# A change to a kernel

A Trainium2 kernel in raw Bass. Each change is traced through the code before it is run; then its result is given, and at the end why.

## The inputs

The reference program's inputs, by name, type and shape:

~~~text
x: float32 [64, 32, 256]
ctx_1024: float32 [64, 257, 256]
mask_Bx1xSxS2_bf0: bool [64, 1, 32, 257]
L0_xattn_q_w: float32 [256, 256]
L0_xattn_q_b: float32 [256]
L0_xattn_k_w: float32 [256, 256]
L0_xattn_k_b: float32 [256]
L0_xattn_v_w: float32 [256, 256]
L0_xattn_v_b: float32 [256]
L0_xattn_o_w: float32 [256, 256]
L0_xattn_o_b: float32 [256]
L0_attn_Wq: float32 [256, 256]
L0_attn_bq: float32 [256]
L0_attn_Wk: float32 [256, 256]
L0_attn_bk: float32 [256]
L0_attn_Wv: float32 [256, 256]
L0_attn_bv: float32 [256]
L0_attn_Wo: float32 [256, 256]
L0_attn_bo: float32 [256]
L0_ffn_weight: float8_e4m3fn [256, 256]
L0_ffn_weight_scale: float32 []
L0_ffn_bias: float32 [256]
L1_xattn_w_q: float32 [256, 256]
L1_xattn_b_q: float32 [256]
L1_xattn_w_k: float32 [256, 256]
L1_xattn_b_k: float32 [256]
L1_xattn_w_v: float32 [256, 256]
L1_xattn_b_v: float32 [256]
L1_xattn_w_o: float32 [256, 256]
L1_xattn_b_o: float32 [256]
L1_attn_gate_w1: float32 [256, 64]
L1_attn_gate_b1: float32 [64]
L1_attn_gate_w2: float32 [64, 32]
L1_attn_gate_b2: float32 [32]
L1_attn_U_w: float32 [256, 32]
L1_attn_V_w: float32 [256, 32]
L1_attn_conv_w: float32 [256, 3]
L1_attn_out_w: float32 [32, 256]
L1_attn_out_b: float32 [256]
L1_ffn_router_w: float32 [256, 8]
L1_ffn_router_b: float32 [8]
L1_ffn_sw1: float32 [256, 512]
L1_ffn_sb1: float32 [512]
L1_ffn_sw2: float32 [512, 256]
L1_ffn_sb2: float32 [256]
L1_ffn_rw1: float32 [8, 256, 512]
L1_ffn_rb1: float32 [8, 512]
L1_ffn_rw2: float32 [8, 512, 256]
L1_ffn_rb2: float32 [8, 256]
~~~

## The kernel

This version passes the check below. Parts that the changes do not touch are left out, as marked.

~~~python
from contextlib import ExitStack
import numpy as np
import concourse.bass as bass
from concourse import mybir
F32 = mybir.dt.float32
F32R = mybir.dt.float32r
BF16 = mybir.dt.bfloat16
I32 = mybir.dt.int32
U8 = mybir.dt.uint8
FP8 = mybir.dt.float8e4
ALU = mybir.AluOpType
ACT = mybir.ActivationFunctionType
AX = mybir.AxisListType
B, S, D = 64, 32, 256
SK = 257
SP = SK + SK % 2
P = 128
NT = B * S // P
BT = P // S
H, DH = 16, 16
G = H // BT
L = BT
KC = D // P
U = 4
R, GH = 32, 64
E, HID = 8, 512
EX = E + 1
HM = HID // P
TG = 4
EPS = 1e-5
MASKED = -1e30
CAUSAL = -1e9
def build(nc, a):
    with ExitStack() as ctx:
        def sb(name, shape, dt=F32):
            return ctx.enter_context(nc.sbuf_tensor(name, shape, dt))
        def sem(name):
            return ctx.enter_context(nc.semaphore(name))
        class Scratch(ExitStack):
            def __call__(self, name, shape, dt=F32):
                return self.enter_context(nc.sbuf_tensor(name, shape, dt))
        psum = ctx.enter_context(nc.psum_tensor("psum", [P, 8, 512], F32))
        x = sb("x", [P, NT, D])
        ln_mv = sb("ln_mv", [P, NT, 2])
        ln_rstd = sb("ln_rstd", [P, NT])
# ... lines 46 to 55 left out
        x_stats = sem("x_stats")
# ... lines 57 to 59 left out
        def hold(eng, semaphore, count):
            if eng not in passed:
                passed[eng] = sem(f"passed_{len(passed)}")
            eng.wait_ge(semaphore, count)
            eng.sem_inc(passed[eng], 1)
        def link(dve, ins, n=1):
            ins.then_inc(chain, 1)
            chained[0] += 1
            dve.wait_ge(chain, chained[0])
        layers = ["xattn0", "attn0", "ffn0", "xattn1", "mix1", "moe1"]
        var_ready, sqrt_ready, rstd_ready = sem("var_ready"), sem("sqrt_ready"), sem("rstd_ready")
        def dve_variance(dve):
            mean, var, tmp = ln_mv[:, :, 0], ln_mv[:, :, 1], ln_tmp[:, 0, :]
            link(dve, nc.vector.tensor_tensor(tmp, bn_out[:, :, 1], bn_out[:, :, 4], ALU.subtract))
            link(dve, nc.vector.tensor_tensor(mean, bn_out[:, :, 1], bn_out[:, :, 4], ALU.add))
            link(dve, nc.vector.tensor_scalar(mean, mean, 0.5, None, ALU.mult))
            link(dve, nc.vector.scalar_tensor_tensor(out=tmp, in0=tmp, scalar=0.25, in1=tmp, op0=ALU.mult, op1=ALU.mult))
            link(dve, nc.vector.tensor_tensor(var, bn_out[:, :, 2], bn_out[:, :, 5], ALU.add))
            nc.vector.scalar_tensor_tensor(out=var, in0=var, scalar=1.0 / D, in1=tmp, op0=ALU.mult,
                                           op1=ALU.add).then_inc(var_ready, 1)
        def act_sqrt(act, n):
            act.wait_ge(var_ready, layers.index(n) + 1)
            nc.scalar.activation(ln_tmp[:, 0, :], ln_mv[:, :, 1], ACT.Sqrt, bias=eps[:, 0:1]).then_inc(sqrt_ready, 1)
        def dve_rstd(dve, n):
            dve.wait_ge(sqrt_ready, layers.index(n) + 1)
            r, s = ln_rstd[:, :], ln_tmp[:, 1, :]
            link(dve, nc.vector.reciprocal(r, ln_tmp[:, 0, :]))
            link(dve, nc.vector.scalar_tensor_tensor(out=s, in0=ln_mv[:, :, 1], scalar=eps[:, 0:1], in1=r,
                                                     op0=ALU.add, op1=ALU.mult))
            link(dve, nc.vector.tensor_tensor(s, s, r, ALU.mult))
            link(dve, nc.vector.tensor_scalar(s, s, -0.5, 1.5, ALU.mult, ALU.add))
            ins = nc.vector.tensor_tensor(r, r, s, ALU.mult)
            ins.then_inc(rstd_ready, 1)
            dve.wait_ge(rstd_ready, layers.index(n) + 1)
        def dve_normalise(t, out):
            return nc.vector.tensor_scalar(out, x[:, t, :], ln_mv[:, t, 0:1], ln_rstd[:, bass.ds(t, 1)],
                                           ALU.subtract, ALU.mult)
        class Small:
            def __init__(self, name, cross):
                self.name, self.cross = name, cross
# ... lines 100 to 105 left out
        sm = {s: sem(f"small_{s}") for s in (
            "norm_ready", "xT_done", "xT_ready", "biased", "qk_done", "v_done", "v_ready", "rope_parts", "rope_ready", "qkT_done",
            "qbd_ready", "kT_ready", "scores_done", "max_ready", "shifted", "exp_ready", "sum_ready", "rinv_ready", "pT_done",
            "pT_ready", "pv_done", "heads_ready", "oT_done", "oT_ready", "out_done", "x_biased", "x_updated", "stats_ready")}
# ... lines 110 to 119 left out
        def bank(u, k):
            return psum[:, 2 * u + k, :]
        def steps(eng, step):
            for s in range(U):
                step(lambda d: (s - d, (s - d) % U), lambda d: s - d >= 0)
            with eng.Fori(1, NT // U) as i:
                for u in range(U):
                    step(lambda d: (U * i + u - d, (u - d) % U), lambda d: True)
            for s in range(NT, NT + U):
                step(lambda d: (s - d, (s - d) % U), lambda d: s - d < NT)
# ... lines 130 to 137 left out
            def scores(u, r):
                nc.tensor.matmul(bank(u, r)[:, 0:D], ident_b[:], causal_b[:].unsqueeze(1).broadcast_to([P, D // S, S]),
                                 start=True, stop=False, skip_group_check=True)
                for k in range(KC):
                    for b in range(BT):
                        j = k * BT + b
                        mm = nc.tensor.matmul(bank(u, r)[:, j * S:(j + 1) * S], sm_qbd[64 * r:64 * r + 64, u, k, b, :],
                                              sm_kT[64 * r:64 * r + 64, u, k, b * S:(b + 1) * S],
                                              start=False, stop=(j == KC * BT - 1), skip_group_check=True)
                return mm
# ... lines 148 to 258 left out
        def spread_heads(copy, src, dst):
            for r in range(2):
                for rb in range(2):
                    v = src[64 * rb:64 * rb + 64, 0:D].rearrange("p (bb j r q) -> p r bb j q", bb=BT // 2, j=L // 2, r=2)[:, r]
                    w = dst[64 * r:64 * r + 64].rearrange("p j (bb rb) q -> p rb bb j q", rb=2)[:, rb]
                    ins = copy(w, v)
            return ins
        def small_vector(dve, c):
# ... lines 267 to 271 left out
            def step(n, live):
# ... lines 273 to 287 left out
                if live(1):
# ... lines 289 to 303 left out
                    dve.wait_ge(sm["rope_parts"], 3 * (first + t + 1))
                    nc.vector.tensor_tensor(qk, cs3, sn3, ALU.add).then_inc(sm["rope_ready"], 1)
                if live(4):
                    t, u = n(4)
                    dve.wait_ge(sm["out_done"], first + t + 1)
                    dve.wait_ge(sm["x_biased"], first + t + 1)
                    nc.vector.tensor_tensor(x[:, t, :], bank(u, 1)[:, 0:D], x[:, t, :], ALU.add).then_inc(sm["x_updated"], 1)
                if live(4):
                    t, u = n(4)
# ... lines 313 to 319 left out
                if live(2):
# ... lines 321 to 323 left out
                    top = sm_max[:, u, :].rearrange("p (r j) -> p r j", r=2)
                    nc.vector.tensor_reduce(top, sc, AX.X, ALU.max).then_inc(sm["max_ready"], 1)
                    dve.wait_ge(sm["max_ready"], first + t + 1)
                    nc.vector.tensor_tensor(sm_p[:, u, :, :].rearrange("p (r j) s -> p r j s", r=2), sc,
                                            top.unsqueeze(3).broadcast_to([P, 2, BT * G // 2, S]),
                                            ALU.subtract).then_inc(sm["shifted"], 1)
            steps(dve, step)
            dve.wait_ge(sm["stats_ready"], 1 + first + NT)
        def spread_queries(eng, dst, src):
            return eng.tensor_tensor(
                dst.rearrange("p b (l q) -> p b l q", l=L),
                src.rearrange("p (b q) -> p b q", b=BT).unsqueeze(2).broadcast_to([P, BT, L, S]),
                head_scale[:].unsqueeze(1).unsqueeze(3).broadcast_to([P, BT, L, S]), ALU.mult)
        def pick_heads(src, rinv, dst):
            for l in range(L):
                q = slice(S * l, S * l + S)
                v = src[q].rearrange("p k (j l d) -> p l (k j) d", l=L, d=DH)[:, l]
                r = rinv[q].unsqueeze(2).broadcast_to([S, rinv.shape[1], DH])
                o = dst[q]
                if len(o.shape) == 4:
                    v, r = (z.rearrange("p (g b) d -> p g b d", g=G) for z in (v, r))
                ins = nc.vector.tensor_tensor(o, v, r, ALU.mult)
            return ins
        def row_stats(dve, t, updated, count, stats):
            hold(dve, updated, count)
            nc.vector.bn_stats(bn_out[:, t, :], x[:, t, :]).then_inc(stats, 1)
        def pool_bias(pool, norm_ready, x_biased, bias_ready, b_o, before=0):
            pool.wait_ge(bias_ready, 1)
            with pool.Fori(0, NT) as t:
                pool.wait_ge(norm_ready, before + t + 1)
                nc.gpsimd.tensor_tensor(x[:, t, :], x[:, t, :], b_o, ALU.add).then_inc(x_biased, 1)
        f8_bias = sb("f8_bias", [P, D])
        f8_ws = sb("f8_ws", [P, 1])
        f8_bits = sb("f8_bits", [P, KC * D], U8)
        f8_w = sb("f8_w", [P, KC, D], BF16)
        f8 = {s: sem(f"ffn0_{s}") for s in (
            "weights_loaded", "w_ready", "norm_ready", "amax_ready", "scale_ready", "inv_ready", "scaled", "exponent_ready",
            "magic_ready", "added", "q_ready", "total_ready", "qT_done", "qT_ready", "out_done", "x_biased", "x_updated",
            "stats_ready")}
        def ffn_weights(dve):
            dve.wait_ge(f8["weights_loaded"], 16 * 3)
            link(dve, nc.vector.tensor_copy(f8_int[:], f8_bits[:]))
            link(dve, nc.vector.tensor_scalar(f8_mag[:], f8_int[:], 127, None, ALU.bitwise_and))
            link(dve, nc.vector.tensor_scalar(f8_high[:], f8_mag[:], 120.0, None, ALU.is_ge))
            link(dve, nc.vector.scalar_tensor_tensor(out=f8_byte[:], in0=f8_high[:], scalar=-8.0, in1=f8_int[:],
                                                     op0=ALU.mult, op1=ALU.add))
            nc.vector.scalar_tensor_tensor(out=f8_w[:].rearrange("p k n -> p (k n)"), in0=f8_high[:], scalar=1.0,
                                           in1=f8_byte[:].bitcast(FP8), op0=ALU.add, op1=ALU.mult).then_inc(f8["w_ready"], 1)
        def ffn_vector(dve):
            dve_rstd(dve, "ffn0")
            with dve.Fori(0, NT // U) as i:
                n = lambda u: U * i + u + 1
                hold(dve, f8["stats_ready"], 1 + U * i)
                for u in range(U):
                    dve_normalise(U * i + u, f8_xn[:, u, :]).then_inc(f8["norm_ready"], 1)
                for u in range(U):
                    dve.wait_ge(f8["norm_ready"], n(u))
                    nc.vector.tensor_reduce(f8_amax[:, u:u + 1], f8_xn[:, u, :], AX.X, ALU.max,
                                            apply_absolute_value=True).then_inc(f8["amax_ready"], 1)
                dve.wait_ge(f8["amax_ready"], n(U - 1))
                nc.vector.tensor_scalar(f8_scale[:], f8_amax[:], 1e-12, 1.0 / 448.0, ALU.max, ALU.mult).then_inc(f8["scale_ready"], 1)
                dve.wait_ge(f8["scale_ready"], i + 1)
                nc.vector.reciprocal(f8_inv[:], f8_scale[:]).then_inc(f8["inv_ready"], 1)
                nc.vector.tensor_scalar(f8_total[:], f8_scale[:], f8_ws[:, 0:1], None, ALU.mult).then_inc(f8["total_ready"], 1)
                dve.wait_ge(f8["inv_ready"], i + 1)
                for u in range(U):
                    nc.vector.tensor_scalar(f8_xn[:, u, :], f8_xn[:, u, :], f8_inv[:, u:u + 1], None,
                                            ALU.mult).then_inc(f8["scaled"], 1)
                for u in range(U):
                    dve.wait_ge(f8["scaled"], n(u))
                    nc.vector.tensor_scalar(f8_magic[:, u, :].bitcast(I32), f8_xn[:, u, :].bitcast(I32), 0x7F800000, None,
                                            ALU.bitwise_and).then_inc(f8["exponent_ready"], 1)
                for u in range(U):
                    dve.wait_ge(f8["exponent_ready"], n(u))
                    nc.vector.tensor_scalar(f8_magic[:, u, :], f8_magic[:, u, :], 2.0 ** -6, 1.5 * 2.0 ** 20, ALU.max,
                                            ALU.mult).then_inc(f8["magic_ready"], 1)
                for u in range(U):
                    dve.wait_ge(f8["magic_ready"], n(u))
                    nc.vector.tensor_tensor(f8_xn[:, u, :], f8_xn[:, u, :], f8_magic[:, u, :], ALU.add).then_inc(f8["added"], 1)
                for u in range(U):
                    dve.wait_ge(f8["added"], n(u))
                    nc.vector.tensor_tensor(f8_q[:, u, :], f8_xn[:, u, :], f8_magic[:, u, :], ALU.subtract).then_inc(f8["q_ready"], 1)
                dve.wait_ge(f8["total_ready"], i + 1)
                for u in range(U):
                    t = U * i + u
                    dve.wait_ge(f8["out_done"], n(u))
                    dve.wait_ge(f8["x_biased"], n(u))
                    nc.vector.scalar_tensor_tensor(out=x[:, t, :], in0=bank(u, 1)[:, 0:D], scalar=f8_total[:, u:u + 1],
                                                   in1=x[:, t, :], op0=ALU.mult, op1=ALU.add).then_inc(f8["x_updated"], 1)
                for u in range(U):
                    row_stats(dve, U * i + u, f8["x_updated"], n(u), f8["stats_ready"])
            dve.wait_ge(f8["stats_ready"], 1 + NT)
        def ffn_tensor(pe):
            pe.wait_ge(f8["w_ready"], 1)
            with pe.Fori(0, NT // U) as i:
                n = lambda u: U * i + u + 1
                for u in range(U):
                    pe.wait_ge(f8["q_ready"], n(u))
                    for k in range(KC):
                        mm = nc.tensor.transpose(bank(u, 0).bitcast(BF16)[:, k * P:(k + 1) * P], f8_q[:, u, k * P:(k + 1) * P], ident_b[:])
                    mm.then_inc(f8["qT_done"], 1)
                for u in range(U):
                    pe.wait_ge(f8["qT_ready"], n(u))
                    for k in range(KC):
                        mm = nc.tensor.matmul(bank(u, 1)[:, 0:D], f8_qT[:, u, k, :], f8_w[:, k, :], start=(k == 0), stop=(k == KC - 1))
                    mm.then_inc(f8["out_done"], 1)
        def ffn_scalar(act):
            act_sqrt(act, "ffn0")
            with act.Fori(0, NT // U) as i:
                for u in range(U):
                    act.wait_ge(f8["qT_done"], U * i + u + 1)
                    nc.scalar.activation(f8_qT[:, u, :, :].rearrange("p k s -> p (k s)"), bank(u, 0).bitcast(BF16)[:, 0:D],
                                         ACT.Copy).then_inc(f8["qT_ready"], 1)
        x1_xn = sm_xn
        x1_wq = sb("x1_wq", [P, KC, D])
        x1_wk = sb("x1_wk", [P, KC, D])
        x1_wv = sb("x1_wv", [P, KC, D])
        x1_wo = sb("x1_wo", [P, KC, D])
        x1_bq = sb("x1_bq", [P, KC])
        x1_bk = sb("x1_bk", [P, KC])
        x1_bv = sb("x1_bv", [P, KC, P])
# ... lines 445 to 456 left out
        J = BT * G
        def x1q_vector(dve):
            dve_rstd(dve, "xattn1")
            dve.wait_ge(x1["weights_loaded"], 16 * 8)
            dve.wait_ge(x1["bias_product"], 1)
            nc.vector.tensor_tensor(x1_bo[:], bank(0, 0)[:, 0:D], x1_bo[:], ALU.add).then_inc(x1["bias_ready"], 1)
            for i in range(NT // U + 1):
                for u in range(U if i < NT // U else 0):
                    if i > 0:
                        dve.wait_ge(x1["xT_done"], 1 + U * i)
                    dve_normalise(U * i + u, x1_xn[:, u, :]).then_inc(x1["norm_ready"], 1)
                if i > 0:
                    dve.wait_ge(x1["q_ready"], KC * i)
                    cols = slice((i - 1) * U * P, i * U * P)
                    for r in range(2):
# ... lines 472 to 474 left out
        def x1q_tensor(pe):
            pe.wait_ge(x1["weights_loaded"], 16 * 8)
            for k in range(KC):
                mm = nc.tensor.matmul(bank(0, 0)[:, 0:D], x1_bv[:, k, :], x1_wo[:, k, :], start=(k == 0), stop=(k == KC - 1))
            mm.then_inc(x1["bias_product"], 1)
            pe.wait_ge(x1["bias_ready"], 1)
            with pe.Fori(0, NT // U) as i:
                for u in range(U):
                    pe.wait_ge(x1["norm_ready"], U * i + u + 1)
                    for k in range(KC):
                        mm = nc.tensor.transpose(bank(u, 0)[:, k * P:(k + 1) * P], x1_xn[:, u, k * P:(k + 1) * P], ident[:])
# ... lines 486 to 492 left out
        def context_high(act, t, par, k):
            act.wait_ge(x1["ctx_loaded"], 16 * (t + 1))
            nc.scalar.activation(x1_cs[par][0][:, k, :], x1_ctx[:, k, :], ACT.Copy).then_inc(x1["ctx_high"], 1)
        def mask(act, t, par):
            act.wait_ge(x1["mask_loaded"], 16 * (t + 1))
            nc.scalar.activation(x1_mask[par][:, :, 0:SK], x1_mask8[:], ACT.Copy).then_inc(x1["mask_ready"], 1)
        def queries_high(act, t):
            nc.scalar.activation(x1_qhigh[:].rearrange("p h g c -> p g h c"),
                                 x1_qT[:, :, bass.ds(t * P, P)].rearrange("p g (h c) -> p g h c", h=2),
                                 ACT.Copy).then_inc(x1["q_high"], 1)
# ... lines 503 to 520 left out
        ORDER = [(0, "k0", 1, 0), (1, "k1", 1, 0), (2, "plT", 1, -1), (3, "v", 1, 0),
# ... lines 522 to 524 left out
        PIECES = len(ORDER)
        LEAD = 13
        HJ = J // 2
        STACK = 2 * 32 + HJ
        def kv_bank(n):
            return psum[:, n % 2, :]
        def place(kind, b=0):
            return next(n for n, (_, k, bb, _) in enumerate(ORDER) if (k, bb) == (kind, b))
        def kv_count(n, t):
            return PIECES // 2 * (t + 1) + n // 2 - (LEAD // 2 - n % 2)
        def kv_free(eng, n, t):
            eng.wait_ge(x1[f"kv{n % 2}_free"], kv_count(n, t))
        def kv_done(eng, n, t):
            eng.wait_ge(x1[f"kv{n % 2}_done"], kv_count(n, t))
        def kv_taken(eng, n, t):
            eng.wait_ge(x1[f"kv{n % 2}_free"], kv_count(n, t) + 1)
        def x1_tiles(eng, tile):
            tile(0, 0, False, True, True)
            with eng.Fori(0, (NT - 2) // 2) as i:
                for n in range(2):
                    tile(2 * i + (1 + n), (1 + n) % 2, True, True, True)
            tile(NT - 1, (NT - 1) % 2, True, True, False)
            tile(NT, NT % 2, True, False, False)
        def exact(out, pairs, first, last, **kw):
            for n, (v, w) in enumerate(pairs):
                mm = nc.tensor.matmul(out, v, w, start=(first and n == 0), stop=(last and n == len(pairs) - 1), **kw)
            return mm
        def parts(v, w):
            return ((v[0], w[0]), (v[0], w[1]), (v[1], w[0]))
# ... lines 554 to 589 left out
        def x1_no_piece(pe, n, t):
            kv_free(pe, n, t)
            pe.sem_inc(x1[f"kv{n % 2}_done"], 1)
            pe.sem_inc(x1[f"kv{n % 2}_free"], 1)
# ... lines 594 to 603 left out
            def last_key(t, h):
                kv_taken(pe, place("plT", h), t)
                nc.tensor.matmul(psum[:, 6 + h, :], x1_plT[:], x1_vlbd[:, h, :, :].rearrange("p j d -> p (j d)"),
                                 start=False, stop=True, skip_group_check=True).then_inc(x1["last_done"], 1)
# ... lines 608 to 743 left out
            def inverse(h, n):
                c = slice(h * HJ, (h + 1) * HJ)
                nc.vector.tensor_scalar(x1_void[:, c], x1_nmax[:, c], 1e10, 0.0, ALU.mult, ALU.mult)
                nc.vector.reciprocal(x1_rinv[:, c], x1_sum[:, c]).then_inc(x1["rinv_ready"], 1)
                dve.wait_ge(x1["rinv_ready"], 2 * n + 1)
                nc.vector.tensor_tensor(x1_rinv[:, c], x1_rinv[:, c], x1_void[:, c], ALU.add).then_inc(x1["rinv_ready"], 1)
            def heads(h, n):
                dve.wait_ge(x1["rinv_ready"], 2 * n + 2)
                dve.wait_ge(x1["last_done"], n + 1)
                c = slice(h * HJ, (h + 1) * HJ)
                pick_heads(psum[:, 6 + h:7 + h, :], x1_rinv[:, c], x1_o[:, c, :]).then_inc(x1["heads_ready"], 1)
# ... lines 755 to 792 left out
        def x1_pool_weights(pool):
            pool.wait_ge(x1["weights_loaded"], 16 * 8)
            pool.wait_ge(var_ready, layers.index("xattn1") + 1)
            for v in x1_mask:
                nc.gpsimd.memset(v[:], 0.0).then_inc(x1["zeroed"], 1)
            for v in (x1_plT, x1_vls):
                nc.gpsimd.memset(v[:].bitcast(F32), 0.0).then_inc(x1["zeroed"], 1)
            for w, (high, low) in ((x1_wk, x1_wks), (x1_wv, x1_wvs)):
                nc.gpsimd.tensor_copy(high[:], w[:]).then_inc(x1["w_split"], 1)
                pool.wait_ge(x1["w_split"], 1 if w is x1_wk else 3)
                nc.gpsimd.tensor_tensor(low[:], w[:], high[:].bitcast(F32), ALU.subtract).then_inc(x1["w_split"], 1)
        def x1_pool(pool):
            def context(t, par):
                high, low = x1_cs[par]
                pool.wait_ge(x1["ctx_high"], KC * (t + 1))
                nc.gpsimd.tensor_tensor(low[:], x1_ctx[:], high[:].bitcast(F32), ALU.subtract).then_inc(x1["ctx_split"], 1)
            def queries(t):
                own = x1_qT[:, :, bass.ds(t * P, P)].rearrange("p g (h c) -> p g h c", h=2)
                hold(pool, x1["q_high"], t + 1)
                nc.gpsimd.tensor_tensor(x1_qlow[:].rearrange("p h g c -> p g h c"), own, x1_qhigh[:].rearrange("p h g c -> p g h c").bitcast(F32),
                                        ALU.subtract).then_inc(x1["q_low"], 1)
            def spread(t, h):
                if h == 0:
                    pool.wait_ge(x1["q_low"], t + 1)
                for dst, src in ((x1_qh, x1_qhigh), (x1_ql, x1_qlow)):
                    shape = [P, 2 * G, L, S]
                    ins = nc.gpsimd.tensor_tensor(
                        dst[:, h].rearrange("p g b (l q) -> p (g b) l q", l=L),
                        src[:, h].rearrange("p g (b q) -> p (g b) q", b=2).unsqueeze(2).broadcast_to(shape),
                        head_scale[:].unsqueeze(1).unsqueeze(3).broadcast_to(shape), ALU.mult)
                ins.then_inc(x1["qbd_ready"], 1)
            context(0, 0)
            queries(0)
            spread(0, 0)
            spread(0, 1)
            def tile(t, par, before, own, after):
                if after:
                    if before:
                        pool.wait_ge(x1["scores_done"], J * t)
                    context(t + 1, 1 - par)
                if own:
                    if before:
                        pool.wait_ge(x1["last_done"], 2 * t)
                    kv_taken(pool, place("vl"), t - 1)
                    shape = [STACK, 2, G, 64]
                    for h in range(2):
                        ins = nc.gpsimd.tensor_tensor(
                            x1_vlbd[:, h].rearrange("p (b g) d -> p b g d", b=2),
                            x1_vls[:, h * D:(h + 1) * D].rearrange("p (g d) -> p g d", g=G).unsqueeze(1).broadcast_to(shape),
                            row_pick[:].rearrange("p (b g) -> p b g", b=2).unsqueeze(3).broadcast_to(shape), ALU.mult)
                    ins.then_inc(x1["vlbd_ready"], 1)
                if after:
                    queries(t + 1)
                    for h in range(2):
                        pool.wait_ge(x1["scores_done"], J * t + HJ * (h + 1))
                        spread(t + 1, h)
            x1_tiles(pool, tile)
        on_u, on_v = slice(GH, GH + R), slice(GH + R, GH + 2 * R)
        mx_w = sb("mx_w", [P, KC, GH + 2 * R])
        mx_b1 = sb("mx_b1", [GH, 1])
        mx_w2 = sb("mx_w2", [GH, R])
        mx_b2 = sb("mx_b2", [GH + R, 1])
        mx_conv = sb("mx_conv", [P, KC, 3])
        mx_wo = sb("mx_wo", [GH + R, D])
        mx_bo = sb("mx_bo", [P, D])
        mx_keep = sb("mx_keep", [P, U * P])
        mx = {s: sem(f"mix1_{s}") for s in (
            "weights_loaded", "taps_ready", "bias_ready", "norm_ready", "xT_done", "xT_ready", "huv_done", "h_ready",
            "gate_done", "gate_ready", "sum_ready", "gu_ready", "glob_ready", "out_done", "x_biased", "x_updated", "stats_ready")}
        ROUNDS = NT // U
        def turned(u):
            return psum[:, 5 + 2 * (u // 2), (u % 2) * D:(u % 2 + 1) * D]
        def mix_vector(dve):
            dve.wait_ge(mx["weights_loaded"], 16 * 8)
            for k in range(KC):
                for j in range(3):
                    nc.vector.tensor_scalar(mx_taps[:, k, j, :], ident[:], mx_conv[:, k, j:j + 1], None,
                                            ALU.mult).then_inc(mx["taps_ready"], 1)
            for xT in mx_xT:
                for j, first in ((0, 0), (2, S + 1)):
                    nc.vector.memset(xT[:, j, :, first:first + U * P - S + 1:S], 0.0).then_inc(mx["taps_ready"], 1)
            dve_rstd(dve, "mix1")
            def normalise(i):
                if i > 0:
                    dve.wait_ge(mx["xT_done"], U * i)
                for u in range(U):
                    dve_normalise(U * i + u, sm_xn[:, u, :]).then_inc(mx["norm_ready"], 1)
            normalise(0)
            for i in range(ROUNDS):
                n = lambda u: U * i + u + 1
                if i + 1 < ROUNDS:
                    normalise(i + 1)
                dve.wait_ge(mx["huv_done"], i + 1)
                dve.wait_ge(mx["h_ready"], i + 1)
                nc.vector.tensor_tensor_scan(mx_sum[on_u, :], mx_keep[on_v, :], psum[on_v, 1, :], 0.0, ALU.mult,
                                             ALU.add).then_inc(mx["sum_ready"], 1)
                dve.wait_ge(mx["gate_ready"], i + 1)
                nc.vector.tensor_tensor(mx_gu[on_u, :], psum[on_u, 1, :], mx_gate[on_u, :], ALU.mult).then_inc(mx["gu_ready"], 1)
                dve.wait_ge(mx["gu_ready"], i + 1)
                dve.wait_ge(mx["sum_ready"], i + 1)
                nc.vector.tensor_tensor(mx_glob[on_u, :], mx_gu[on_u, :], mx_sum[on_u, :], ALU.mult).then_inc(mx["glob_ready"], 1)
                for u in range(U):
                    dve.wait_ge(mx["out_done"], n(u))
                    dve.wait_ge(mx["x_biased"], n(u))
                    nc.vector.tensor_tensor(x[:, U * i + u, :], bank(u, 0)[:, 0:D], x[:, U * i + u, :], ALU.add).then_inc(mx["x_updated"], 1)
                for u in range(U):
                    row_stats(dve, U * i + u, mx["x_updated"], n(u), mx["stats_ready"])
            dve.wait_ge(mx["stats_ready"], NT)
        def mix_tensor(pe):
            pe.wait_ge(mx["weights_loaded"], 16 * 8)
            def turn(i):
                for u in range(U):
                    pe.wait_ge(mx["norm_ready"], U * i + u + 1)
                    for k in range(KC):
                        mm = nc.tensor.transpose(turned(u)[:, k * P:(k + 1) * P], sm_xn[:, u, k * P:(k + 1) * P], ident[:])
                    mm.then_inc(mx["xT_done"], 1)
            turn(0)
            pe.wait_ge(mx["taps_ready"], 3 * KC + 4)
            for i in range(ROUNDS):
# ... lines 912 to 916 left out
                for u in range(U):
                    if i > 0:
                        pe.wait_ge(mx["x_updated"], U * (i - 1) + u + 1)
                    for k in range(KC):
                        for j in range(3):
# ... lines 922 to 936 left out
            def take(i):
                for u in range(U):
                    act.wait_ge(mx["xT_done"], U * i + (u // 2 + 1) * 2)
                    for j, (s0, s1) in enumerate(((0, S - 1), (0, S), (1, S))):
                        src = turned(u).rearrange("p (k b s) -> p k b s", k=KC, b=BT)
                        dst = mx_xT[i % 2][:, j, :, 1 + u * P:1 + (u + 1) * P].rearrange("p k (b s) -> p k b s", b=BT)
                        ins = nc.scalar.activation(dst[:, :, :, s0:s1], src[:, :, :, s0:s1], ACT.Copy)
                    ins.then_inc(mx["xT_ready"], 1)
# ... lines 945 to 958 left out
        me = {s: sem(f"moe1_{s}") for s in (
            "weights_loaded", "router_split", "norm_ready", "xT_done", "xh_ready", "xl_ready", "lT_done", "lT_ready", "logits_done", "logits_read",
            "exp_ready", "gate_ready", "gT_done", "gT_ready", "raw_loaded", "w1h", "w1_split", "w2_split",
            "up_done", "h_ready", "hh_ready", "hl_ready", "down_done", "acc_ready", "stored")}
        def split(dve, high, low, src, sem_h, count, sem_l):
            nc.vector.tensor_copy(high, src).then_inc(sem_h, 1)
            dve.wait_ge(sem_h, count)
            nc.vector.tensor_tensor(low, src, high.bitcast(F32), ALU.subtract).then_inc(sem_l, 1)
        def moe_weights(dve, e, par):
            dve.wait_ge(me["raw_loaded"], 16 * (e + 1))
            split(dve, me_wh[par][:, 0, :], me_wl[par][:, 0, :], me_raw[:, 0, :], me["w1h"], 2 * e + 1, me["w1_split"])
            split(dve, me_wh[par][:, 1, :], me_wl[par][:, 1, :], me_raw[:, 1, :], me["w1h"], 2 * e + 2, me["w2_split"])
# ... lines 971 to 1005 left out
        def logits():
            return bank(3, 1)[:, 0:NT * E].rearrange("p (t e) -> p t e", t=NT)
# ... lines 1008 to 1025 left out
        def moe_prep_scalar(act):
            act_sqrt(act, "moe1")
            with act.Fori(0, NT // U) as i:
                for u in range(U):
                    t = U * i + u
                    hold(act, me["xT_done"], t + 1)
                    nc.scalar.activation(me_xh[:, :, bass.ds(t * P, P)], bank(u, 0)[:, 0:D].rearrange("p (k s) -> p k s", k=KC),
                                         ACT.Copy).then_inc(me["xh_ready"], 1)
                hold(act, me["lT_done"], i + 1)
                nc.scalar.activation(me_lT[:, bass.ds(i * (U * P), U * P)], bank(1, 1)[0:E, :], ACT.Copy).then_inc(me["lT_ready"], 1)
            act.wait_ge(me["logits_read"], 1)
            nc.scalar.activation(me_pr[:], me_pr[:], ACT.Exp).then_inc(me["exp_ready"], 1)
        NG = NT // TG
        def down_psum(gr, tau):
            return psum[:, 4 + 2 * (gr % 2) + tau // 2, (tau % 2) * D:(tau % 2) * D + D]
        def moe_experts(eng, expert):
            expert(0, 0)
            gates_turned(eng)
            with eng.Fori(0, (EX - 3) // 2) as i:
                for n in range(2):
                    expert(2 * i + (1 + n), (1 + n) % 2)
            expert(EX - 2, (EX - 2) % 2)
            expert(EX - 1, (EX - 1) % 2)
        def gates_turned(eng):
            for i in range(NT // U):
                if eng is nc.tensor:
                    if i == 0:
                        eng.wait_ge(me["h_ready"], HM * NG)
                        eng.wait_ge(me["gate_ready"], 1)
                    for u in range(U):
                        mm = nc.tensor.transpose(psum[0:EX, i, u * P:(u + 1) * P], me_gate[:, U * i + u, :], ident[:])
                    mm.then_inc(me["gT_done"], 1)
                elif eng is nc.scalar:
                    eng.wait_ge(me["gT_done"], i + 1)
                    nc.scalar.copy(me_gT[:, i * U * P:(i + 1) * U * P], psum[0:EX, i, :]).then_inc(me["gT_ready"], 1)
# ... lines 1061 to 1097 left out
        def moe_scalar(act):
            nc.scalar.preload_act_table(ACT.Gelu)
            def expert(e, par):
                for gr in range(NG):
                    for m in range(HM):
                        n = HM * (NG * e + gr) + m + 1
                        hold(act, me["up_done"], 1 + n)
                        bias = me_b1[:, e, m:m + 1] if isinstance(e, int) else me_b1[:, bass.ds(e, 1), m:m + 1].rearrange("p e m -> p (e m)")
                        nc.scalar.activation(me_h[:, m, :], psum[:, m, :], ACT.Gelu, bias=bias).then_inc(me["h_ready"], 1)
            moe_experts(act, expert)
        def moe_vector(dve):
            def expert(e, par):
                for gr in range(NG):
# ... lines 1111 to 1115 left out
                    for tau in range(TG):
                        t = TG * gr + tau
                        nc.vector.scalar_tensor_tensor(out=x[:, t, :], in0=down_psum(gr, tau), scalar=me_gate[:, t, bass.ds(e, 1)],
                                                       in1=x[:, t, :], op0=ALU.mult, op1=ALU.add).then_inc(me["acc_ready"], 1)
                    if gr == 1 and not (isinstance(e, int) and e == EX - 1):
                        moe_weights(dve, e + 1, 1 - par)
            moe_gates(dve)
            moe_experts(dve, expert)
        with Scratch() as scratch:
# ... lines 1125 to 1133 left out
            sm_cosd = scratch("sm_cosd", [P, 2, D])
            sm_sind = scratch("sm_sind", [P, 2, D])
            sm_vbd = scratch("sm_vbd", [P, U, G, BT, 64])
            sm_qbd = scratch("sm_qbd", [P, U, KC, BT, P])
            sm_kT = scratch("sm_kT", [P, U, KC, P])
            sm_p = scratch("sm_p", [P, U, BT * G, S])
            sm_max = scratch("sm_max", [P, U, BT * G])
            sm_sum = scratch("sm_sum", [P, U, BT * G])
            sm_rinv = scratch("sm_rinv", [P, U, BT * G])
            sm_pT = scratch("sm_pT", [P, U, G, P])
            sm_o = scratch("sm_o", [P, U, BT * G, DH])
            sm_oT = scratch("sm_oT", [P, U, KC, BT, S])
            f8_xn = scratch("f8_xn", [P, U, D])
            f8_magic = scratch("f8_magic", [P, U, D])
            f8_q = scratch("f8_q", [P, U, D], BF16)
            f8_qT = scratch("f8_qT", [P, U, KC, P], BF16)
            f8_amax = scratch("f8_amax", [P, U])
            f8_scale = scratch("f8_scale", [P, U])
            f8_inv = scratch("f8_inv", [P, U])
            f8_total = scratch("f8_total", [P, U])
            f8_int = scratch("f8_int", [P, KC * D], I32)
            f8_mag = scratch("f8_mag", [P, KC * D], I32)
            f8_high = scratch("f8_high", [P, KC * D])
            f8_byte = scratch("f8_byte", [P, KC * D], U8)
        with Scratch() as scratch:
            x1_xT = scratch("x1_xT", [P, KC, U * P])
            x1_qT = scratch("x1_qT", [P, G, NT * P])
            x1_mask = [scratch(f"x1_mask{n}", [S, BT, SP], BF16) for n in range(2)]
            x1_wks = [scratch(f"x1_wk{n}", [P, KC, D], F32R) for n in ("h", "l")]
            x1_wvs = [scratch(f"x1_wv{n}", [P, KC, D], F32R) for n in ("h", "l")]
            x1_cs = [[scratch(f"x1_ctx{par}{n}", [P, KC, BT * SP + BT * G], F32R) for n in ("h", "l")] for par in range(2)]
            x1_qhigh = scratch("x1_qhigh", [P, 2, G, 2 * S], F32R)
# ... lines 1166 to 1209 left out
        def _(sp):
            for dst, src in ((ident, "ident"), (eps, "eps"), (head_scale, "head_scale"), (rope_cos, "rope_cos"),
                             (rope_sin, "rope_sin"), (causal, "causal"), (hide, "hide"),
                             (row_pick, "row_pick")):
                sp.dma_start(dst[:], a[src]).then_inc(consts_loaded, 16)
            sp.dma_start(f8_bits[:], a["ffn0_w"]).then_inc(f8["weights_loaded"], 16)
            sp.dma_start(f8_ws[:], a["ffn0_ws"]).then_inc(f8["weights_loaded"], 16)
            sp.dma_start(f8_bias[:], a["ffn0_bias"]).then_inc(f8["weights_loaded"], 16)
            sp.dma_start(x[:], x_tiles).then_inc(x_loaded, 16)
            for c in smalls:
                for w, dst in (("w_qkv", c.w_qkv), ("w_o", c.w_o), ("b_qk", c.b_qk), ("b_v", c.b_v), ("b_o", c.b_o)):
                    sp.dma_start(dst[:], a[f"{c.name}_{w}"]).then_inc(c.weights_loaded, 16)
                if c.cross:
                    for u in range(U):
                        sp.dma_start(sm_cT[:, u], a["ctx32"][u]).then_inc(c.ctx_loaded[u], 16)
                    with sp.Fori(1, NT // U) as i:
                        for u in range(U):
                            hold(sp, sm["v_done"], U * (i - 1) + u + 1)
                            sp.dma_start(sm_cT[:, u], a["ctx32"][U * i + u]).then_inc(c.ctx_loaded[u], 16)
            for dst, src in ((x1_wq, "wq"), (x1_wk, "wk"), (x1_wv, "wv"), (x1_wo, "wo"), (x1_bq, "bq"), (x1_bk, "bk"),
                             (x1_bv, "bv"), (x1_bo, "bo")):
                sp.dma_start(dst[:], a[f"xattn1_{src}"]).then_inc(x1["weights_loaded"], 16)
            for dst, src in ((mx_w[:], "w"), (mx_b1[:], "b1"), (mx_w2[:], "w2"), (mx_b2[on_u, :], "b2"), (mx_conv[:], "conv"),
                             (mx_wo[on_u, :], "wo"), (mx_bo[:], "bo"), (mx_keep[on_v, :], "keep")):
                sp.dma_start(dst, a[f"mix1_{src}"]).then_inc(mx["weights_loaded"], 16)
            for dst, src in ((me_b1, "b1"), (me_b2, "b2"), (me_rw, "rw"), (me_rb, "rb"), (me_before, "before")):
                sp.dma_start(dst[:], a[f"moe1_{src}"]).then_inc(me["weights_loaded"], 16)
            sp.dma_start(x1_ctx[:], a["ctx"][0]).then_inc(x1["ctx_loaded"], 16)
            sp.dma_start(x1_mask8[:], a["mask"][0]).then_inc(x1["mask_loaded"], 16)
            with sp.Fori(1, NT) as t:
                hold(sp, x1["ctx_split"], t)
                sp.dma_start(x1_ctx[:], a["ctx"][t]).then_inc(x1["ctx_loaded"], 16)
                hold(sp, x1["mask_ready"], 1 + t)
                sp.dma_start(x1_mask8[:], a["mask"][t]).then_inc(x1["mask_loaded"], 16)
            with sp.Fori(0, EX) as e:
                hold(sp, me["w2_split"], 1 + e)
                sp.dma_start(me_raw[:], a["moe1_w"][e]).then_inc(me["raw_loaded"], 16)
            for gr in range(NG):
                sp.wait_ge(me["acc_ready"], TG * (NG * (EX - 1) + gr + 1))
                sp.dma_start(out_tiles[:, TG * gr:TG * (gr + 1), :], x[:, TG * gr:TG * (gr + 1), :]).then_inc(me["stored"], 16)
            sp.wait_ge(me["stored"], 16 * NG)
        @block.tensor
        def _(pe):
            for s in (x1["xT_done"], me["lT_ready"], me["up_done"], me["down_done"]):
                pe.sem_inc(s, 1)
            pe.wait_ge(consts_loaded, 16 * 8)
            pe.wait_ge(consts_cast, 3)
            small_tensor(pe, small["xattn0"])
            small_tensor(pe, small["attn0"])
            ffn_tensor(pe)
            x1q_tensor(pe)
            x1_tensor(pe)
            mix_tensor(pe)
            moe_prep_tensor(pe)
            moe_tensor(pe)
        @block.scalar
        def _(act):
            act.wait_ge(consts_loaded, 16 * 8)
            small_scalar(act, small["xattn0"])
            small_scalar(act, small["attn0"])
            ffn_scalar(act)
            x1q_scalar(act)
            x1_scalar(act)
            mix_scalar(act)
            moe_prep_scalar(act)
            moe_scalar(act)
        @block.vector
        def _(dve):
            for s in (x_stats, sm["stats_ready"], f8["stats_ready"], me["w2_split"]):
                dve.sem_inc(s, 1)
            dve.wait_ge(consts_loaded, 16 * 8)
            ffn_weights(dve)
            dve.wait_ge(x_loaded, 16)
            with dve.Fori(0, NT) as t:
                nc.vector.bn_stats(bn_out[:, t, :], x[:, t, :]).then_inc(x_stats, 1)
            dve.wait_ge(x_stats, 1 + NT)
            dve_variance(dve)
            small_vector(dve, small["xattn0"])
            dve_variance(dve)
            small_vector(dve, small["attn0"])
            dve_variance(dve)
            ffn_vector(dve)
            dve_variance(dve)
            x1q_vector(dve)
            x1_vector(dve)
            dve_variance(dve)
            mix_vector(dve)
            dve_variance(dve)
            moe_prep_vector(dve)
            moe_vector(dve)
        @block.gpsimd
        def _(pool):
            pool.sem_inc(x1["mask_ready"], 1)
            nc.gpsimd.memset(sm_vbd[:], 0.0).then_inc(sm_zeroed, 1)
            pool.wait_ge(consts_loaded, 16 * 8)
            nc.gpsimd.tensor_copy(ident_b[:], ident[:]).then_inc(consts_cast, 1)
            nc.gpsimd.tensor_copy(causal_b[:], causal[:]).then_inc(consts_cast, 1)
            nc.gpsimd.tensor_copy(hide_b[:], hide[:]).then_inc(consts_cast, 1)
            for c in smalls:
                pool_bias(pool, sm["norm_ready"], sm["x_biased"], c.bias_ready, c.b_o[:], c.before)
            pool_bias(pool, f8["norm_ready"], f8["x_biased"], f8["w_ready"], f8_bias[:])
            x1_pool_weights(pool)
            pool_bias(pool, x1["norm_ready"], x1["x_biased"], x1["bias_ready"], x1_bo[:])
            x1_pool(pool)
            pool_bias(pool, mx["norm_ready"], mx["x_biased"], mx["taps_ready"], mx_bo[:])
def layout(inputs):
    f = {k: np.asarray(v) for k, v in inputs.items()}
    out = {}
    rows = lambda w: np.ascontiguousarray(w.reshape(KC, P, -1).transpose(1, 0, 2))
    wide = lambda v: np.ascontiguousarray(np.broadcast_to(v.reshape(1, -1), (P, v.size)))
    heads = lambda w, order=range(G): np.ascontiguousarray(
        w.reshape(G, 2, 2, DH, -1)[list(order)].transpose(2, 0, 3, 1, 4).reshape(P, KC, -1))
    parity = [g for r in range(2) for g in range(r, G, 2)]
# ... lines 1323 to 1390 left out
def kernel(**inputs):
    import concourse.bacc as bacc
    from concourse.bass_utils import run_bass_kernel_spmd
    arrays = layout(inputs)
    nc = bacc.Bacc("TRN2", target_bir_lowering=False, num_devices=1)
    args = {}
    for name, v in arrays.items():
        args[name] = nc.dram_tensor(f"in_{name}", v.shape, mybir.dt.from_np(v.dtype), kind="ExternalInput").ap()
    args["out"] = nc.dram_tensor("out_x", (B * S, D), F32, kind="ExternalOutput").ap()
    build(nc, args)
    r = run_bass_kernel_spmd(nc, [{f"in_{k}": v for k, v in arrays.items()}], core_ids=[0])
    return r.results[0]["out_x"].reshape(B, S, D)
~~~

## The check

Each version is built for the chip and then run in the instruction-level simulator with its race detector on. The run must end, and the outputs must be finite and agree with the reference within bounds. A version can fail by a data race, a semaphore race, a deadlock, NaN or inf, wrong values, a read of memory that it has not written, or a refusal by the build. The simulator fills memory that was never written with NaN and refuses most reads of bytes that still belong to an earlier tile.

## Change 1, to the kernel above

~~~diff
--- before.py
+++ after.py
@@ -357,9 +357,10 @@
         f8_bits = sb("f8_bits", [P, KC * D], U8)
         f8_w = sb("f8_w", [P, KC, D], BF16)
         f8 = {s: sem(f"ffn0_{s}") for s in (
-            "weights_loaded", "w_ready", "norm_ready", "amax_ready", "scale_ready", "inv_ready", "scaled", "exponent_ready",
+            "weights_loaded", "w_ready", "shift_ready", "norm_ready", "amax_ready", "scale_ready", "inv_ready", "scaled", "exponent_ready",
             "magic_ready", "added", "q_ready", "total_ready", "qT_done", "qT_ready", "out_done", "x_biased", "x_updated",
             "stats_ready")}
+        ROUNDS = NT // U
         def ffn_weights(dve):
             dve.wait_ge(f8["weights_loaded"], 16 * 3)
             link(dve, nc.vector.tensor_copy(f8_int[:], f8_bits[:]))
@@ -371,51 +372,63 @@
                                            in1=f8_byte[:].bitcast(FP8), op0=ALU.add, op1=ALU.mult).then_inc(f8["w_ready"], 1)
         def ffn_vector(dve):
             dve_rstd(dve, "ffn0")
-            with dve.Fori(0, NT // U) as i:
-                n = lambda u: U * i + u + 1
-                hold(dve, f8["stats_ready"], 1 + U * i)
-                for u in range(U):
-                    dve_normalise(U * i + u, f8_xn[:, u, :]).then_inc(f8["norm_ready"], 1)
-                for u in range(U):
-                    dve.wait_ge(f8["norm_ready"], n(u))
-                    nc.vector.tensor_reduce(f8_amax[:, u:u + 1], f8_xn[:, u, :], AX.X, ALU.max,
+            nc.vector.scalar_tensor_tensor(out=f8_shift[:], in0=ln_mv[:, :, 0], scalar=-1.0, in1=ln_rstd[:], op0=ALU.mult,
+                                           op1=ALU.mult).then_inc(f8["shift_ready"], 1)
+            def scales(i):
+                for u in range(U):
+                    dve.wait_ge(f8["norm_ready"], U * i + u + 1)
+                    nc.vector.tensor_reduce(f8_amax[:, u:u + 1], f8_xn[:, i % 2, u, :], AX.X, ALU.max,
                                             apply_absolute_value=True).then_inc(f8["amax_ready"], 1)
-                dve.wait_ge(f8["amax_ready"], n(U - 1))
+                dve.wait_ge(f8["amax_ready"], U * (i + 1))
                 nc.vector.tensor_scalar(f8_scale[:], f8_amax[:], 1e-12, 1.0 / 448.0, ALU.max, ALU.mult).then_inc(f8["scale_ready"], 1)
                 dve.wait_ge(f8["scale_ready"], i + 1)
                 nc.vector.reciprocal(f8_inv[:], f8_scale[:]).then_inc(f8["inv_ready"], 1)
-                nc.vector.tensor_scalar(f8_total[:], f8_scale[:], f8_ws[:, 0:1], None, ALU.mult).then_inc(f8["total_ready"], 1)
-                dve.wait_ge(f8["inv_ready"], i + 1)
-                for u in range(U):
-                    nc.vector.tensor_scalar(f8_xn[:, u, :], f8_xn[:, u, :], f8_inv[:, u:u + 1], None,
-                                            ALU.mult).then_inc(f8["scaled"], 1)
-                for u in range(U):
-                    dve.wait_ge(f8["scaled"], n(u))
-                    nc.vector.tensor_scalar(f8_magic[:, u, :].bitcast(I32), f8_xn[:, u, :].bitcast(I32), 0x7F800000, None,
+                nc.vector.tensor_scalar(f8_total[:, i % 2, :], f8_scale[:], f8_ws[:, 0:1], None, ALU.mult).then_inc(f8["total_ready"], 1)
+            def outputs(i):
+                dve.wait_ge(f8["total_ready"], i + 1)
+                for u in range(U):
+                    t = U * i + u
+                    dve.wait_ge(f8["out_done"], t + 1)
+                    dve.wait_ge(f8["x_biased"], t + 1)
+                    nc.vector.scalar_tensor_tensor(out=x[:, t, :], in0=bank(u, 1)[:, 0:D], scalar=f8_total[:, i % 2, u:u + 1],
+                                                   in1=x[:, t, :], op0=ALU.mult, op1=ALU.add).then_inc(f8["x_updated"], 1)
+                for u in range(U):
+                    row_stats(dve, U * i + u, f8["x_updated"], U * i + u + 1, f8["stats_ready"])
+            scales(0)
+            for i in range(ROUNDS):
+                for u in range(U):
+                    if i > 0:
+                        dve.wait_ge(f8["q_ready"], U * (i - 1) + u + 1)
+                    dve.wait_ge(f8["scaled"], U * i + u + 1)
+                    nc.vector.tensor_scalar(f8_magic[:, u, :].bitcast(I32), f8_xn[:, i % 2, u, :].bitcast(I32), 0x7F800000, None,
                                             ALU.bitwise_and).then_inc(f8["exponent_ready"], 1)
                 for u in range(U):
-                    dve.wait_ge(f8["exponent_ready"], n(u))
+                    dve.wait_ge(f8["exponent_ready"], U * i + u + 1)
                     nc.vector.tensor_scalar(f8_magic[:, u, :], f8_magic[:, u, :], 2.0 ** -6, 1.5 * 2.0 ** 20, ALU.max,
                                             ALU.mult).then_inc(f8["magic_ready"], 1)
-                for u in range(U):
-                    dve.wait_ge(f8["magic_ready"], n(u))
-                    nc.vector.tensor_tensor(f8_xn[:, u, :], f8_xn[:, u, :], f8_magic[:, u, :], ALU.add).then_inc(f8["added"], 1)
-                for u in range(U):
-                    dve.wait_ge(f8["added"], n(u))
-                    nc.vector.tensor_tensor(f8_q[:, u, :], f8_xn[:, u, :], f8_magic[:, u, :], ALU.subtract).then_inc(f8["q_ready"], 1)
-                dve.wait_ge(f8["total_ready"], i + 1)
+                if i + 1 < ROUNDS:
+                    scales(i + 1)
+                if i > 0:
+                    outputs(i - 1)
+                for u in range(U):
+                    dve.wait_ge(f8["added"], U * i + u + 1)
+                    nc.vector.tensor_tensor(f8_q[:, u, :], f8_xn[:, i % 2, u, :], f8_magic[:, u, :], ALU.subtract).then_inc(f8["q_ready"], 1)
+            outputs(ROUNDS - 1)
+            dve.wait_ge(f8["stats_ready"], NT)
+        def ffn_pool(pool):
+            pool.wait_ge(f8["w_ready"], 1)
+            for i in range(ROUNDS):
                 for u in range(U):
                     t = U * i + u
-                    dve.wait_ge(f8["out_done"], n(u))
-                    dve.wait_ge(f8["x_biased"], n(u))
-                    nc.vector.scalar_tensor_tensor(out=x[:, t, :], in0=bank(u, 1)[:, 0:D], scalar=f8_total[:, u:u + 1],
-                                                   in1=x[:, t, :], op0=ALU.mult, op1=ALU.add).then_inc(f8["x_updated"], 1)
-                for u in range(U):
-                    row_stats(dve, U * i + u, f8["x_updated"], n(u), f8["stats_ready"])
-            dve.wait_ge(f8["stats_ready"], 1 + NT)
+                    pool.wait_ge(f8["norm_ready"], t + 1)
+                    nc.gpsimd.tensor_tensor(x[:, t, :], x[:, t, :], f8_bias[:], ALU.add).then_inc(f8["x_biased"], 1)
+                for u in range(U):
+                    pool.wait_ge(f8["magic_ready"], U * i + u + 1)
+                    v = f8_xn[:, i % 2, u, :]
+                    nc.gpsimd.tensor_tensor(v, v, f8_magic[:, u, :], ALU.add).then_inc(f8["added"], 1)
         def ffn_tensor(pe):
             pe.wait_ge(f8["w_ready"], 1)
-            with pe.Fori(0, NT // U) as i:
+            for i in range(ROUNDS):
                 n = lambda u: U * i + u + 1
                 for u in range(U):
                     pe.wait_ge(f8["q_ready"], n(u))
@@ -429,7 +442,23 @@
                     mm.then_inc(f8["out_done"], 1)
         def ffn_scalar(act):
             act_sqrt(act, "ffn0")
-            with act.Fori(0, NT // U) as i:
+            act.wait_ge(f8["shift_ready"], 1)
+            def normalise(i):
+                for u in range(U):
+                    t = U * i + u
+                    nc.scalar.activation(f8_xn[:, i % 2, u, :], x[:, t, :], ACT.Identity, bias=f8_shift[:, t:t + 1],
+                                         scale=ln_rstd[:, t:t + 1]).then_inc(f8["norm_ready"], 1)
+            def scale(i):
+                act.wait_ge(f8["inv_ready"], i + 1)
+                for u in range(U):
+                    v = f8_xn[:, i % 2, u, :]
+                    nc.scalar.activation(v, v, ACT.Identity, scale=f8_inv[:, u:u + 1]).then_inc(f8["scaled"], 1)
+            normalise(0)
+            scale(0)
+            for i in range(ROUNDS):
+                if i + 1 < ROUNDS:
+                    normalise(i + 1)
+                    scale(i + 1)
                 for u in range(U):
                     act.wait_ge(f8["qT_done"], U * i + u + 1)
                     nc.scalar.activation(f8_qT[:, u, :, :].rearrange("p k s -> p (k s)"), bank(u, 0).bitcast(BF16)[:, 0:D],
@@ -859,7 +888,6 @@
         mx = {s: sem(f"mix1_{s}") for s in (
             "weights_loaded", "taps_ready", "bias_ready", "norm_ready", "xT_done", "xT_ready", "huv_done", "h_ready",
             "gate_done", "gate_ready", "sum_ready", "gu_ready", "glob_ready", "out_done", "x_biased", "x_updated", "stats_ready")}
-        ROUNDS = NT // U
         def turned(u):
             return psum[:, 5 + 2 * (u // 2), (u % 2) * D:(u % 2 + 1) * D]
         def mix_vector(dve):
@@ -1143,14 +1171,15 @@
             sm_pT = scratch("sm_pT", [P, U, G, P])
             sm_o = scratch("sm_o", [P, U, BT * G, DH])
             sm_oT = scratch("sm_oT", [P, U, KC, BT, S])
-            f8_xn = scratch("f8_xn", [P, U, D])
+            f8_xn = scratch("f8_xn", [P, 2, U, D])
             f8_magic = scratch("f8_magic", [P, U, D])
             f8_q = scratch("f8_q", [P, U, D], BF16)
             f8_qT = scratch("f8_qT", [P, U, KC, P], BF16)
             f8_amax = scratch("f8_amax", [P, U])
             f8_scale = scratch("f8_scale", [P, U])
             f8_inv = scratch("f8_inv", [P, U])
-            f8_total = scratch("f8_total", [P, U])
+            f8_total = scratch("f8_total", [P, 2, U])
+            f8_shift = scratch("f8_shift", [P, NT])
             f8_int = scratch("f8_int", [P, KC * D], I32)
             f8_mag = scratch("f8_mag", [P, KC * D], I32)
             f8_high = scratch("f8_high", [P, KC * D])
@@ -1275,7 +1304,7 @@
             moe_scalar(act)
         @block.vector
         def _(dve):
-            for s in (x_stats, sm["stats_ready"], f8["stats_ready"], me["w2_split"]):
+            for s in (x_stats, sm["stats_ready"], me["w2_split"]):
                 dve.sem_inc(s, 1)
             dve.wait_ge(consts_loaded, 16 * 8)
             ffn_weights(dve)
@@ -1307,7 +1336,7 @@
             nc.gpsimd.tensor_copy(hide_b[:], hide[:]).then_inc(consts_cast, 1)
             for c in smalls:
                 pool_bias(pool, sm["norm_ready"], sm["x_biased"], c.bias_ready, c.b_o[:], c.before)
-            pool_bias(pool, f8["norm_ready"], f8["x_biased"], f8["w_ready"], f8_bias[:])
+            ffn_pool(pool)
             x1_pool_weights(pool)
             pool_bias(pool, x1["norm_ready"], x1["x_biased"], x1["bias_ready"], x1_bo[:])
             x1_pool(pool)
~~~

### Trace

1. The hunks, in order.
   - The `f8` semaphores gain `shift_ready`, and `ROUNDS = NT // U` moves up. NT = 64·32/128 = 16 and U = 4, so ROUNDS = 4.
   - `ffn_vector`: normalise, scaling and the magic add leave VectorE. `f8_shift` is computed. `scales(i)` and `outputs(i)` become helpers, and `f8_xn` and `f8_total` are indexed by `i % 2`.
   - `ffn_pool` is new: it adds the bias to x and adds `f8_magic` into `f8_xn`.
   - `ffn_tensor` has a Python loop with the same body.
   - `ffn_scalar` gains `normalise` and `scale`.
   - The later `ROUNDS` is dropped. Scratch: `f8_xn` doubles, `f8_total` doubles, `f8_shift` is added.
   - The initial increment of `f8["stats_ready"]` goes, and `ffn_pool` replaces one `pool_bias`.

2. Is `f8_shift` written before it is read, from settled inputs? `dve_rstd` ends with a wait on `rstd_ready`, and the mean was settled by `link` in `dve_variance`. The shift then increments `shift_ready`, and ScalarE has `act.wait_ge(f8["shift_ready"], 1)` before the first `normalise`. The affine rstd·x − mean·rstd is the old normalisation. ScalarE takes [P,1] bias and scale operands. x is settled as well, because the preceding layer waited for its `stats_ready` on VectorE before the variance.

3. Removed waits. `hold(dve, f8["stats_ready"], 1 + U * i)` went with the old loop, and the +1 offset went with the initial increment. The end wait is now NT = 16, which equals 16 `bn_stats` increments. The wait on `inv_ready` moved to ScalarE in `scale`. The old `total_ready` wait sits in `outputs`. Counts agree.

4. Can the rotation deadlock? Round 0: ScalarE does normalise(0), VectorE scales(0) sets `inv_ready` = 1, and ScalarE scale(0) sets `scaled` = 4. VectorE computes exponents and magic. ScalarE meanwhile normalises round 1 without a wait, so scales(1) gets `norm_ready` 5..8. GpSimd adds the bias to x (1..4) and then `added` 1..4. VectorE writes q, PE transposes, ScalarE copies, PE multiplies. Round 1: scales(2) needs `norm_ready` 9..12 from ScalarE's loop trip 1, which follows the copies of trip 0, and those need only q(0). No cycle appears. The last trip, i = 3, has no scales(4), runs outputs(2) and q(3), then outputs(3). It ends.

5. Does `normalise(i+1)` overwrite an `f8_xn` slot still in use? For normalise(2), slot 0 was last read by q(0). ScalarE has waited `qT_done` 1..4, and PE's transposes wait `q_ready` 1..4. Those lines order it. Within a round, the in-place `scale` waits `inv_ready`, behind all `amax_ready` reads. VectorE's bit mask waits `scaled`, and GpSimd's add waits `magic_ready`, which is behind the mask read. The q subtraction waits `added`.

6. Does the bias add race with the read of x by ScalarE? GpSimd waits `norm_ready` t + 1, which the reading activation itself increments. The later update waits `x_biased`. Ordered.

7. `f8_magic`, `f8_q`, `f8_qT` and PSUM. The next mask waits `q_ready` of the previous round, so `f8_magic` is free. q(1) overwrites `f8_q` after outputs(0) waited `out_done` 1..4, which PE reaches after its transposes. `bank(u, 0)` is rewritten after PE waited `qT_ready`. `bank(u, 1)` in round 1 is multiplied only after q(1), queued on VectorE behind outputs(0); VectorE is strict FIFO. `f8_qT` is rewritten after `qT_done` of the next round, behind PE's earlier matmuls, which complete in program order.

8. `f8_amax`, `f8_scale`, `f8_inv`. scales(i+1) rewrites `f8_inv`; VectorE has already waited `scaled` to U·(i+1), so ScalarE has read it. `f8_scale` was read by reciprocal(i) and total(i), and VectorE then waited on `exponent_ready` from later instructions of its own queue. `f8_amax` was consumed before `scale_ready`. Nothing is left open there.

9. `f8_total` has two slots. In trip i the code is `if i + 1 < ROUNDS: scales(i + 1)` and only then `if i > 0: outputs(i - 1)`. scales(i+1) writes slot (i+1) % 2, and outputs(i−1) reads slot (i−1) % 2. These are the same slot. Are two slots still enough? By hand:
   - Before trip 0: scales(0) writes slot 0.
   - Trip 0: scales(1) writes slot 1, with no outputs.
   - Trip 1: scales(2) writes slot 0, then outputs(0) reads slot 0. Round 0's factor is gone.
   - Trip 2: scales(3) writes slot 1, then outputs(1) reads slot 1. Round 1's factor is gone.
   - Trip 3: outputs(2) reads slot 0, holding round 2, which is right. outputs(3) reads slot 1, right.
   So three live rounds meet two slots, and eight of the sixteen tiles take a later round's factors.

10. Is the write by scales(2) at least ordered before that read? The write increments `total_ready` to 3 on completion. outputs(0) has `dve.wait_ge(f8["total_ready"], i + 1)` with i = 0, so it waits for 1, reached two rounds earlier. The other waits before the first update are `out_done` ≥ 1 and `x_biased` ≥ 1, both produced from round 0 and independent of total(2). No VectorE instruction queued after total(2) is waited on either. The read is `scalar=f8_total[:, i % 2, u:u + 1]`, a [P,1] operand, directly after the producer on the same engine. The Trainium skill's VectorE page states that the pipeline drain does not make such a same-engine read-after-write safe, and that a [P,1] statistic used by the next op is read stale without a semaphore. Hence the two accesses are unordered, whatever value lands.

11. Remaining places. Sizes: `f8_xn` grows 4096 bytes per partition, `f8_total` 16, `f8_shift` 64; the total cannot be formed from the printed lines. One more semaphore is added. GpSimd's new operands are all SBUF. The moved `ROUNDS` is defined before `mix_vector` uses it.

12. Weighing. The fault of steps 9 and 10 is present on every schedule. The write of `f8_total` by scales(2) and its read by outputs(0) conflict with no semaphore between them, so the race detector should report that in trip 1, before any output is compared. Were it silent on this pair, the wrong factors for rounds 0 and 1 should give wrong values. A data race is the forecast, with wrong values as the alternative.

Verdict before the run: it fails with a data race (chance of passing: 3 in 100).

### Result

The version failed with a data race.

~~~text
RaceCondition: Single-core race (core 0)
READ(f8_total) without proper synchronization with prior op WRITE(f8_total) which is DVE instruction #674, but this READ is only synchronized with DVE instructions through #672.
Prior Instruction I-7349 : DVE TensorScalarPtr out=[dt.float32@f8_total_set:[[8, 128], [1, 4]]] in=[dt.float32@f8_scale_set:[[4, 128], [1, 4]], dt.float32@f8_ws_set:[[1, 128], [1, 1]]] op0=AluOpType.mult reverse0=False op1=AluOpType.bypass reverse1=False apply_transpose=False is_tensor_scalar_addr=False is_scalar_tensor_tensor=False is_tensor_tensor_scan=False negate_second_output=False  update:S[ffn0_total_ready]++1
Current Instruction I-7353 : DVE TensorScalarPtr wait:S[ffn0_x_biased]>=1 out=[dt.float32@x_set:[[4096, 128], [1, 256]]] in=[dt.float32@psum_set+512:[[4096, 128], [1, 256]], dt.float32@f8_total_set:[[8, 128], [1, 1]], dt.float32@x_set:[[4096, 128], [1, 256]]] op0=AluOpType.mult reverse0=False op1=AluOpType.add reverse1=False apply_transpose=False is_tensor_scalar_addr=False is_scalar_tensor_tensor=True is_tensor_tensor_scan=False negate_second_output=False  update:S[ffn0_x_updated]++1
~~~

## Trying a fix

Steps 9 and 10 found this: I-7349, DVE #674, is the f8_total write of scales(2), and I-7353 is the slot 0 read of outputs(0), synchronised only through #672. Three rounds are live, so a third slot supplies what is missing and keeps the rotation.

~~~diff
--- before.py
+++ after.py
@@ -384,5 +384,5 @@
                 dve.wait_ge(f8["scale_ready"], i + 1)
                 nc.vector.reciprocal(f8_inv[:], f8_scale[:]).then_inc(f8["inv_ready"], 1)
-                nc.vector.tensor_scalar(f8_total[:, i % 2, :], f8_scale[:], f8_ws[:, 0:1], None, ALU.mult).then_inc(f8["total_ready"], 1)
+                nc.vector.tensor_scalar(f8_total[:, i % 3, :], f8_scale[:], f8_ws[:, 0:1], None, ALU.mult).then_inc(f8["total_ready"], 1)
             def outputs(i):
                 dve.wait_ge(f8["total_ready"], i + 1)
@@ -391,5 +391,5 @@
                     dve.wait_ge(f8["out_done"], t + 1)
                     dve.wait_ge(f8["x_biased"], t + 1)
-                    nc.vector.scalar_tensor_tensor(out=x[:, t, :], in0=bank(u, 1)[:, 0:D], scalar=f8_total[:, i % 2, u:u + 1],
+                    nc.vector.scalar_tensor_tensor(out=x[:, t, :], in0=bank(u, 1)[:, 0:D], scalar=f8_total[:, i % 3, u:u + 1],
                                                    in1=x[:, t, :], op0=ALU.mult, op1=ALU.add).then_inc(f8["x_updated"], 1)
                 for u in range(U):
@@ -1179,5 +1179,5 @@
             f8_scale = scratch("f8_scale", [P, U])
             f8_inv = scratch("f8_inv", [P, U])
-            f8_total = scratch("f8_total", [P, 2, U])
+            f8_total = scratch("f8_total", [P, 3, U])
             f8_shift = scratch("f8_shift", [P, NT])
             f8_int = scratch("f8_int", [P, KC * D], I32)
~~~

With i % 3, scales(i+1) and outputs(i-1) use different slots. Slot 0 is rewritten only by scales(3), after outputs(0) and its x_updated waits. The total_ready wait i + 1 still covers each factor's own write. f8_total grows by 16 bytes per partition, a small risk to the space total. Rounds 2 and 3, not reached by the failed run, could hide a second fault, and the new ScalarE rounding must stay within bounds; neither looks likely. Chance of passing: 90 in 100.

The patched version passed the check.

The run confirms that three slots remove the reported race and that the outputs agree in the simulator; the patched version was not run on a chip. The patch cures the fault, keeping the change's order and overlap for 16 more bytes per partition. The forecast's "Rounds 2 and 3, not reached by the failed run" is false of round 2: I-7349 is the factor write of scales(2).

## Why change 1 failed

The rule is that order in VectorE's queue does not make a read see the write before it; it comes from the Trainium skill's VectorE page and the message. Before the change each trip wrote `f8_total` once and read it in that same trip behind `total_ready` ≥ i + 1, which counted that write. The waits on `x_updated` then stood before the next trip's write.

A chip would be harmed: a later round's factor overwrites the slot in program order, so rounds 0 and 1 would be scaled by another round's factors, except where a stale read still returned the round's own (not run).

The trace in hindsight. Steps 9 and 10 decided it, by slot arithmetic and then by the wait value of 1 against the needed 3. Step 8 holds too: scales(i+1) rewrites `f8_scale` in trip i after that trip's `exponent_ready` waits, whose instructions follow total(i) in the queue. The patched version keeps the order of steps 4 to 8 and changes only the slots of `f8_total`, so its pass bears those steps out in the simulator.

To carry over. When work is pipelined over a two-slot buffer, list per trip which slot is written and which is read, in program order: a producer running two rounds ahead of the consumer needs the consumer placed first or a third slot. Each read also needs a wait or an explicit drain that orders it after the write of its own round, and each rewrite of a slot must be ordered after the last read of it.
